# A change to a kernel

A Trainium2 kernel in raw Bass. Each change is traced through the code before it is run; then its result is given, and at the end why.

## The inputs

From the reference program:

~~~python
kernel_name = 'mk_audio_tower_d1_tok_audfeat512_r4_6cce78'
~~~

The reference program's inputs, by name, type and shape:

~~~text
x: float32 [64, 750, 128]
L0_tok_W: float32 [128, 2048]
L0_tok_b: float32 [128]
L0_attn_gamma: float32 [128]
L0_attn_beta: float32 [128]
L0_attn_wq1: float32 [512, 128]
L0_attn_wqd: float32 [512, 3]
L0_attn_wk1: float32 [512, 128]
L0_attn_wkd: float32 [512, 3]
L0_attn_wv1: float32 [512, 128]
L0_attn_wvd: float32 [512, 3]
L0_attn_wout: float32 [128, 512]
L0_ffn_gate_weight: float32 [16, 128]
L0_ffn_w1: float32 [16, 512, 128]
L0_ffn_w2: float32 [16, 128, 512]
~~~

## The kernel

This version passes the check below. Parts that the changes do not touch are left out, as marked.

~~~python
from contextlib import ExitStack
import concourse.bass as bass
from concourse import mybir
F32 = mybir.dt.float32
F32R = mybir.dt.float32r
BF16 = mybir.dt.bfloat16
I32 = mybir.dt.int32
U32 = mybir.dt.uint32
ALU = mybir.AluOpType
ACT = mybir.ActivationFunctionType
AXX = mybir.AxisListType.X
B, T, D = 64, 750, 128
P, S = 16, 8
NT = 93
MR = NT + 1
H, DH = 8, 64
E, F = 16, 512
EPS = 1e-5
GB = 4
NG = B // GB
GM = GB * MR
PIECE = 2 * GM
NPIECE = NG * GB
GT = GB * NT
QB = H * DH // 128
NBLK = 3 * QB
CAP = B * NT + 128
ROWS = E * CAP + 128
NTILE = (2 * B * NT + E * 127) // 128
FB = F // 128
ROUND, QUAD = 12, 4
FULL_AFTER = 11
EARLY = 36
NRE = 24
W1P = E * F // (2 * GB)
ESTRIDE = 32
FIRST = 8
EINV = 0.36787944117144233
C_IOTA, C_BASE, C_TILE, C_BLK, C_REP, C_END = 0, E, 2 * E, 2 * E + 1, 2 * E + 1 + GB, 2 * E + 1 + GB + 128
def build(nc, x, w_tok, b_tok, gamma, beta, wq, wk, wv, cq, ck, cv, w_out, w_gate, w1, w2,
          c_ident, c_bias, c_tri, c_misc, out):
    rows = nc.dram_tensor("expert_rows", [ROWS, D], F32, kind="Internal").ap()
    ctx = ExitStack()
    with ctx:
        def sb(name, shape, dt=F32):
            return ctx.enter_context(nc.sbuf_tensor(name, shape, dt))
        def sem(name):
            return ctx.enter_context(nc.semaphore(name))
        with ExitStack() as phase0:
            first_raw = {q: phase0.enter_context(nc.sbuf_tensor(f"x_first_raw{q}", [D, PIECE], F32)) for q in range(2, FIRST)}
            first_pair = {q: [phase0.enter_context(nc.sbuf_tensor(f"x_first_{part}{q}", [D, PIECE + 2], F32R))
# ... lines 52 to 121 left out
        NR, NX, NO = 6, 4, 2
        DOWN_COLS = 128 // ESTRIDE
        OUT_ROWS = ((0, 80), (80, NT))
        AHEAD = 3
# ... lines 126 to 130 left out
        NA = len(act_e)
# ... lines 132 to 135 left out
        with ExitStack() as phase1:
            def split_sb(name, shape):
                return tuple(phase1.enter_context(nc.sbuf_tensor(f"{name}_{part}", shape, F32R)) for part in ("hi", "lo"))
            x_hi, x_lo = zip(*(split_sb(f"x{u}", [D, PIECE + 2]) for u in range(2)))
            x_raw = [phase1.enter_context(nc.sbuf_tensor(f"x_raw{u}", [D, PIECE], F32)) for u in range(2)]
# ... lines 141 to 151 left out
        psTP = ctx.enter_context(nc.psum_tensor("psTP", [128, 4, 512], F32))
        psSO = ctx.enter_context(nc.psum_tensor("psSO", [128, 4, 512], F32))
        psTok, psP, psV = psTP[:, 0, :], [psTP[:, 1, :], psTP[:, 2, :]], psTP[:, 3, :]
        psS, psO = psSO[:, 0:2, :], psSO[:, 2:4, :]
        psMix = [psTP, psSO]
        psWout = psO[:NT, 0, 384:512]
        psLate = psP[1][:NT, 384:512]
# ... lines 159 to 168 left out
        def sums(t):
            if not isinstance(t, int) or t <= NG:
                return psS[:NT, :, 4 * NT:4 * NT + 4], psS[:NT, :, 4 * NT + 4:4 * NT + 8]
            bank = psTok if t == NG + 1 else psP[0]
            return tuple(bank[:NT, at:at + 8].rearrange("p (a h) -> p a h", a=2) for at in (496, 504))
        psOut = [psX4[:NT, :, :] for psX4 in psMix]
        psX = [psS[:, 0, :], psS[:, 1, :], psV, psTok]
        psUp = [psO[:, 0, :], psO[:, 1, :], psP[0], psP[1]]
        x_in = [sem(f"x_in{u}") for u in range(2)]
# ... lines 178 to 225 left out
        mean_zero, mix_mm, out_add = sem("mean_zero"), sem("mix_mm"), sem("out_add")
        out_done = [sem(f"out_done{p}") for p in range(2)]
        ACT_PIECES = {(0, 0): (4,), (0, 1): (5,), (0, 2): (6,), (0, 3): (7,), (1, 0): (), (1, 1): (), (1, 2): ()}
        POOL_PIECES = {(0, 0): (1, 2), (0, 1): (3, 4), (0, 2): (5,), (0, 3): (6,), (1, 0): (), (1, 1): (), (1, 2): (7,)}
        iota = misc[:NT, C_IOTA:C_IOTA + E]
        def heads(psum, width):
            return psum[:NT, :, 0:4 * width].rearrange("p a (h c) -> p a h c", c=width)
        def wait(eng, s, value):
            if isinstance(value, int) and value <= 0:
                return
            eng.wait_ge(s, value)
        passed = sem("passed")
        def raw(q):
            if isinstance(q, int) and 2 <= q < FIRST:
                return first_raw[q][:, :]
            return None
        def x_pair(q, u):
            if isinstance(q, int) and q in first_pair:
                return first_pair[q]
            return x_hi[u], x_lo[u]
        def wait_x(eng, t, s):
            q = t * GB + s
            if isinstance(q, int) and 2 <= q < FIRST:
                eng.wait_ge(x_first[q // 2], 32)
            elif isinstance(q, int) and q < 2:
                eng.wait_ge(x_in[q], 16)
            else:
                eng.wait_ge(x_in[s % 2], t * (16 * GB // 2) + (16 * (s // 2) + 16 - 16 * (FIRST // 2 - 1)))
        def ln_slot(t):
            return 1 if isinstance(t, int) and t <= 2 else 2
        def wait_apart(eng, s, value):
            wait(eng, s, value)
            if not isinstance(value, int):
                eng.sem_inc(passed, 1)
        class Stage:
            def more(self, t, s):
                return not isinstance(t, int) or t * GB + s + 1 < NPIECE
            def __init__(self, on):
                self.tok, self.norm, self.proj, self.attn, self.gate, self.scat = on
                self.last = self.gate
        def stages(t):
            return Stage([0 <= t - k < NG for k in range(6)])
        WARM = 18
        FULL = Stage([True] * 6)
        LOOP_FROM, LOOP_PAIRS = 6, (NG - 8) // 2
        LAST_T = NG + 4
        def run(eng, step):
            for t in range(LOOP_FROM):
                step(t, t % 2, stages(t))
            with eng.Fori(0, LOOP_PAIRS) as r:
                for t in range(LOOP_FROM, LOOP_FROM + 2):
                    step(r * 2 + t, t % 2, FULL)
            for t in range(LOOP_FROM + 2 * LOOP_PAIRS, LAST_T + 1):
                step(t, t % 2, stages(t))
# ... lines 280 to 285 left out
            def fetch(i, k):
                start = eng.value_load(tab[0:1, bass.ds(i, 1)], min_val=0, max_val=E * CAP)
                wait(eng, xs_tr, i - (NR - 1))
                eng.dma_start(xs[k][:, :], rows[bass.ds(start, 128), :]).then_inc(xs_in[k], 16)
# ... lines 290 to 294 left out
        def fetch_early(eng, first, count):
            if first == 0:
                eng.wait_ge(early_table, 1)
                for u in range(2):
                    eng.wait_ge(scattered[u], 16 * 2 * GB * ((FULL_AFTER + 1 - u) // 2))
            for i in range(first, first + count):
                start = eng.value_load(tab_e[0:1, i:i + 1], min_val=0, max_val=E * CAP)
                wait(eng, xs_tr, i - (NRE - 1))
                eng.dma_start(xsE[i % NRE][:, :], rows[bass.ds(start, 128), :]).then_inc(xs_early[i % NRE], 16)
        BY_ACT = (1, 3, 6, 8, 11)
        def copies(k):
            return k % ROUND in BY_ACT
        def run_tiles(eng, body):
            for k in range(ROUND):
                body(EARLY // ROUND, k)
            with eng.Fori(EARLY // ROUND + 1, NTILE // ROUND - 1) as r:
                for k in range(ROUND):
                    body(r, k)
            for k in range(ROUND):
                body(NTILE // ROUND - 1, k)
        def exists(i):
            return not isinstance(i, int) or i < NTILE
        def expert(eng, copy, i, k, done):
            table = tab_e if isinstance(i, int) and i < EARLY else tab
            at = eng.value_load(table[0:1, bass.ds(i + 128, 1)], min_val=0, max_val=(E - 1) * F)
            wait_apart(eng, up_mm, i - (NX - 1))
            copy(wtile[k % NX][:, :], w1s[:, bass.ds(at, F)]).then_inc(done, 1)
        def at(t, s, *slots):
            return isinstance(t, int) and (t - NG, s) in slots
        def late_slot(t, s):
            return at(t, s, (2, 0), (2, 1), (2, 2), (2, 3), (3, 0))
        LAST_QUADS = range(4, EARLY // QUAD)
        TABLE_QUAD = 4
        def copies_early(i):
            return i % ROUND in BY_ACT or 2 * QUAD <= i < 3 * QUAD
        ACT_EARLY = sum(copies_early(i) for i in range(EARLY))
        def tails(eng):
            for e in range(E):
                start = eng.value_load(taili[0:1, e:e + 1], min_val=0, max_val=E * CAP)
                eng.dma_start(rows[bass.ds(start, 128), :], zeros[:, :]).then_inc(tails_out, 16)
        def store(eng, part):
            lo, hi = OUT_ROWS[part]
            for g in range(NG):
                eng.wait_ge(out_add, g + 1)
                eng.dma_start(out[g * GB:(g + 1) * GB, lo:hi, :].rearrange("b t d -> t b d"),
                              resid[lo:hi, g * GB * D:(g + 1) * GB * D].rearrange("t (b d) -> t b d", d=D))\
                    .then_inc(out_done[part], 16)
            eng.wait_ge(out_done[part], 16 * NG)
        block = ctx.enter_context(nc.Block())
        @block.sync
        def _(sp):
            def load(q, u):
                sp.dma_start(x_raw[u][:, :], x[:, bass.ds(q * PIECE, PIECE)]).then_inc(x_in[u], 16)
            for u in range(2):
                load(u, u)
            for q in range(2, 4):
                sp.dma_start(raw(q), x[:, q * PIECE:(q + 1) * PIECE]).then_inc(x_first[q // 2], 16)
            def load_first(q):
                sp.dma_start(raw(q), x[:, q * PIECE:(q + 1) * PIECE]).then_inc(x_first[q // 2], 16)
            load_first(4)
            load_first(5)
            for dst, src in ((btok[:, :], b_tok), (ident[:, :], c_ident), (gam[:, :], gamma), (bet[:, :], beta),
                             (misc[:, :], c_misc)):
                sp.dma_start(dst, src).then_inc(small_in, 16)
            load_first(6)
            load_first(7)
            for dst, src in ((wqkv_raw[:, 0:QB, :], wq), (wqkv_raw[:, QB:2 * QB, :], wk), (wqkv_raw[:, 2 * QB:, :], wv),
                             (taps[:, 0:QB, :], cq), (taps[:, QB:2 * QB, :], ck), (taps[:, 2 * QB:, :], cv)):
                sp.dma_start(dst, src).then_inc(proj_w_in, 16)
            for q in range(FIRST, FIRST + 2):
                sp.wait_ge(x_lo_done, q - FIRST + 1)
                load(q, q % 2)
            for dst, src in ((bias32[:, :], c_bias), (tri32[:, :], c_tri), (wout[:, :, :], w_out), (wgate[:, :], w_gate)):
                sp.dma_start(dst, src).then_inc(attn_w_in, 16)
            with sp.Fori(FIRST // 2, NPIECE // 2 - 1) as r:
                for u in range(2):
                    sp.wait_ge(x_lo_done, r * 2 + (u + 1))
                    load(r * 2 + (u + 2), u)
            sp.wait_ge(tap_mm, NPIECE)
            sp.dma_start(w2s[0][:, :, :], w2[:, 0, :, :]).then_inc(late_w_in, 16)
            sp.wait_ge(zeros_ready, 1)
            sp.dma_start(rows[E * CAP:ROWS, :], zeros[:, :]).then_inc(zero_tile_out, 16)
            fetch_early(sp, 0, NRE)
            sp.wait_ge(proj_mm, NG * NBLK)
            for j in range(1, FB):
                sp.dma_start(w2s[j][:, :, :], w2[:, j, :, :]).then_inc(late_w_in, 16)
            fetch_early(sp, NRE, EARLY - NRE)
            sp.wait_ge(tail_ready, 1)
            tails(sp)
            fetch_tiles(sp, 0)
            store(sp, 0)
        @block.tensor
        def _(pe):
            def split_product(dst, w_hi, w_lo, x_hi, x_lo, start, stop):
                nc.tensor.matmul(dst, w_hi, x_hi, start=start, stop=False)
                nc.tensor.matmul(dst, w_hi, x_lo, start=False, stop=False)
                return nc.tensor.matmul(dst, w_lo, x_hi, start=False, stop=stop)
# ... lines 392 to 437 left out
            def weights_ready_early(i):
                by_act = sum(copies_early(q) for q in range(i + 1))
                if copies_early(i):
                    pe.wait_ge(w_act_ready, by_act)
                else:
                    pe.wait_ge(w_dve_ready, i + 1 - by_act)
            def weights_ready(r, k):
                by_act = sum(copies(q) for q in range(k + 1))
                r = r - EARLY // ROUND
                if copies(k):
                    pe.wait_ge(w_act_ready, r * len(BY_ACT) + (ACT_EARLY + by_act))
                else:
                    pe.wait_ge(w_dve_ready, r * (ROUND - len(BY_ACT)) + (EARLY - ACT_EARLY + k + 1 - by_act))
            def turn_quad(q):
                wait(pe, xs_evac, QUAD * q)
                for c in range(QUAD):
                    i = q * QUAD + c
                    pe.wait_ge(xs_early[i % NRE], 16 * (i // NRE + 1))
                    nc.tensor.transpose(psTok[:, c * 128:(c + 1) * 128], xsE[i % NRE][:, :], ident[:, :]).then_inc(xs_tr, 1)
# ... lines 457 to 469 left out
            def scores(t, u, s, n):
# ... lines 471 to 478 left out
                for a in range(2):
                    nc.tensor.matmul(psS[:NT, a, 0:4 * NT], ident16[:NT, :NT], bias[:, a, :],
                                     start=True, stop=False, skip_group_check=True)
                for hh in range(4):
                    for a in range(2):
                        lo = 64 * a
                        mm = nc.tensor.matmul(psS[:NT, a, hh * NT:(hh + 1) * NT],
                                              qkv[1 - u][lo:lo + 64, hh, s, :], qkv[1 - u][lo:lo + 64, QB + hh, s, :],
                                              start=False, stop=True, skip_group_check=True)
# ... lines 488 to 497 left out
                for a in range(2):
                    for hh in range(4):
                        mm = nc.tensor.transpose(psPT[a][:, hh * NT:(hh + 1) * NT], prob[:, a, hh, :], ident[:NT, :NT])
                    mm.then_inc(p_tr, 1)
            def turn_values(t, u, f, s, n):
                if s == 0:
                    pe.wait_ge(conv_done, (t - 2) * NBLK)
                wait(pe, p_evac, n * 2)
                for j in range(QB):
                    mm = nc.tensor.transpose(psV[:NT, j * 128:(j + 1) * 128],
                                             qkv[1 - u][:, 2 * QB + j, s, :], ident[:, :])
                mm.then_inc(v_tr, 1)
            def weigh(s, n):
                pe.wait_ge(p_evac, n * 2)
                pe.wait_ge(v_evac, n)
                for hh in range(4):
                    for a in range(2):
                        mm = nc.tensor.matmul(psO[64 * a:64 * a + 64, 0, hh * NT:(hh + 1) * NT],
                                              vrow[(s + 1) % 2][:, 2 * hh + a, :], probT[:, a, hh, :],
                                              start=True, stop=True)
                mm.then_inc(pv_mm, 1)
            pe.wait_ge(zeros_ready, 1)
            def zero_products(dst, count):
                for _ in range(count):
                    nc.tensor.matmul(dst[:, 0:128], zeros[:, :], zeros[:, :], start=True, stop=True)
            zero_products(psV, WARM)
            def out_product(n, dst):
                pe.wait_ge(a_evac, n)
                if dst is psLate:
                    pe.wait_ge(res_add, n - 1)
                for j in range(QB):
                    mm = nc.tensor.matmul(dst, attnT[:, j, :], wout[:, j, :],
                                          start=(j == 0), stop=(j == QB - 1))
                mm.then_inc(out_mm, 1)
            def step(t, u, f):
                for s in range(GB):
                    n = (t - 3) * GB + s
                    prev = f.attn and s > 0 or f.last and s == 0
                    if at(t, s, (3, 0)):
                        turn_quad(0)
                        out_product(n - 1, psLate)
                    if at(t, s, (3, 1)):
                        up_quad(1, 0, 2)
                        turn_quad(2)
                        up_quad(1, 2, 2)
                    if f.attn:
                        scores(t, u, s, n)
                    if prev:
                        turn_prob(t, f, s, n)
                    if f.norm and s == 3:
                        wait(pe, xn_ready, t)
                        wait(pe, conv_done, (t - 2) * NBLK + 9)
                        for b in range(GB):
                            mm = nc.tensor.transpose(psP[1][:, b * NT:(b + 1) * NT], xn[:, b, :], ident[:NT, :NT])
                        mm.then_inc(xnT_tr, 1)
                    if f.norm and s == 0:
                        wait(pe, tok_evac, t)
                        if isinstance(t, int) and t == 1:
                            pe.wait_ge(small_in, 16 * 5)
                        wait(pe, conv_done, (t - 2) * NBLK)
                        for b in range(GB):
                            mm = nc.tensor.transpose(psP[0][:NT, b * D:(b + 1) * D], tokT[:, b * NT:(b + 1) * NT],
                                                     ident[:, :])
                        mm.then_inc(tok_tr, 1)
                    if f.proj:
                        proj(t, u, f, 3 * s)
                    if f.gate and s == 2:
                        wait(pe, hn_ready, t - 3)
                        wait(pe, base_done, t - 4)
                        wait(pe, rw_done, t - 4)
                        for b in range(GB):
                            mm = nc.tensor.transpose(psHn[:, b * NT:(b + 1) * NT], hn[u][:, b, :],
                                                     ident[:NT, :NT])
                        mm.then_inc(hnT_tr, 1)
                    if at(t, s, (3, 2)):
                        up_quad(2, 0, 1)
                    if f.tok:
                        tok_taps(t, s, 0, 1)
                    if at(t, s, (2, 2), (2, 3)):
                        out_product(n - 1, psLate)
                    if at(t, s, (3, 0)):
                        up_quad(0, 0, 1)
                    if prev:
                        weigh(s, n)
                    if at(t, s, (3, 0)):
                        up_quad(0, 1, 1)
                    if at(t, s, (3, 3)):
                        up_quad(2, 1, 1)
                        turn_quad(3)
                        up_quad(2, 2, 1)
                    if f.proj:
                        proj(t, u, f, 3 * s + 1)
                    if f.attn:
                        turn_values(t, u, f, s, n)
                    if f.tok:
                        tok_taps(t, s, 1, 1)
                    if f.gate and s == 3:
                        wait(pe, mask_done, t - 3)
                        wait(pe, pos_done, t - 4)
                        nc.tensor.matmul(psRank[:, :], tri[:, :], mask[:, :], start=True, stop=False)
                        for b in range(GB - 1):
                            later = mask[:, b * E:(b + 1) * E].unsqueeze(1).broadcast_to([NT, GB - 1 - b, E])
                            nc.tensor.matmul(psRank[:, (b + 1) * E:].rearrange("p (b e) -> p b e", e=E), ones16[:, :NT], later,
                                             start=False, stop=(b == GB - 2))
                        for b in range(GB):
                            mm = nc.tensor.matmul(psTot, ones16[:, :], mask[:, b * E:(b + 1) * E],
                                                  start=(b == 0), stop=(b == GB - 1))
                        mm.then_inc(rank_mm, 1)
                        if at(t, s, (3, 3)):
                            up_quad(2, 3, 1)
                    if f.tok:
                        tok_taps(t, s, 2, 1)
                    if f.proj:
                        proj(t, u, f, 3 * s + 2)
                    if prev and not at(t, s, (2, 1), (2, 2), (2, 3)):
                        out_product(n, psWout)
                    if at(t, s, (3, 0)):
                        turn_quad(1)
                        up_quad(0, 2, 2)
                    if at(t, s, (4, 0)):
                        up_quad(3, 0, 2)
                    if f.tok:
                        tok_taps(t, s, 3, 1)
                    if f.gate and s == 2:
                        wait(pe, hnT_evac, t - 3)
                        for b in range(GB):
                            mm = nc.tensor.matmul(psGate[:, b * E:(b + 1) * E], hnT[:, b * NT:(b + 1) * NT],
                                                  wgate[:, :], start=True, stop=True)
                        mm.then_inc(gate_mm, 1)
                    if f.scat and s == 0:
                        wait(pe, rw_done, t - 4)
                        wait(pe, v_evac, n + 1 if f.attn else B)
                        nc.tensor.transpose(psRT, rw[:, :, :].rearrange("p b e -> p (b e)"),
                                            ident[:NT, :NT]).then_inc(rwT_tr, 1)
                    if isinstance(t, int) and t == NG and s == 1:
                        pe.wait_ge(early_tcol, 1)
                        for c in range(2):
                            mm = nc.tensor.matmul(psTok[0:1, c * 128:(c + 1) * 128], tcol_e[:, c:c + 1], ident[:, :],
                                                  start=True, stop=True)
                        mm.then_inc(early_mm, 1)
            run(pe, step)
            def turn(r, k):
                i = r * ROUND + k
                pe.wait_ge(xs_in[k % NR], (r - EARLY // ROUND) * (16 * ROUND // NR) + (16 * (k // NR) + 16))
                wait(pe, xs_evac, i - (NX - 1))
                nc.tensor.transpose(psX[k % NX][:, 0:128], xs[k % NR][:, :], ident[:, :]).then_inc(xs_tr, 1)
            def up(r, k):
                i = r * ROUND + k
                weights_ready(r, k)
                pe.wait_ge(xs_evac, i + 1)
                wait(pe, silu_done, i - (NX - 1))
                for j in range(FB):
                    mm = nc.tensor.matmul(psUp[k % NX][:, j * 128:(j + 1) * 128], wtile[k % NX][:, j * 128:(j + 1) * 128],
                                          xsT[k % NX][:, :], start=True, stop=True)
                mm.then_inc(up_mm, 1)
            def tile(r, k):
                if exists(r * ROUND + (k + AHEAD)):
                    turn(r, k + AHEAD)
                up(r, k)
            turn_quad(4)
            up_quad(3, 2, 2)
            for q in LAST_QUADS:
                up_quad(q, 0, 2)
                if q + 1 in LAST_QUADS:
                    turn_quad(q + 1)
                else:
                    pe.wait_ge(table_ready, 1)
                    for k in range(AHEAD):
                        turn(EARLY // ROUND, k)
                up_quad(q, 2, 2)
                if q == TABLE_QUAD:
                    pe.wait_ge(tcol_ready, 4)
                    pe.wait_ge(rwT_evac, NG)
                    for c in range(2):
                        mm = nc.tensor.matmul(psV[0:1, c * 128:(c + 1) * 128], tcol[:, c:c + 1], ident[:, :],
                                              start=True, stop=True)
                    mm.then_inc(table_mm, 1)
            run_tiles(pe, tile)
            pe.wait_ge(xs_evac, NTILE)
            zero_products(psS[:, 0, :], 6)
            pe.wait_ge(tile_sum, NTILE)
            for j in range(FB):
                mm = nc.tensor.transpose(psTok[:NTILE, j * 128:(j + 1) * 128], part[:, :, j], ident[:, :])
            mm.then_inc(part_tr, 1)
            zero_products(psS[:, 0, :], 3)
            pe.wait_ge(part_evac, 1)
            for j in range(FB):
                mm = nc.tensor.matmul(psV[:, j * E:(j + 1) * E], partT[:NTILE, j * 128:(j + 1) * 128],
                                      owner[:NTILE, :], start=True, stop=True)
            mm.then_inc(sum_mm, 1)
            pe.wait_ge(mean_ready, 1)
            pe.wait_ge(late_w_in, 16 * FB)
            for q in range(E // DOWN_COLS):
                for j in range(FB):
                    for c in range(DOWN_COLS):
                        e = q * DOWN_COLS + c
                        mm = nc.tensor.matmul(psTok[c * ESTRIDE:(c + 1) * ESTRIDE, 0:D],
                                              mean[:, j, e * ESTRIDE:(e + 1) * ESTRIDE], w2s[j][:, e, :],
                                              start=(q == 0 and j == 0), stop=(q == E // DOWN_COLS - 1 and j == FB - 1))
            mm.then_inc(down_mm, 1)
            pe.wait_ge(y_evac, 1)
            nc.tensor.matmul(psV[:, 128:256], misc[:, C_REP:C_REP + 128], ysb[:, :], start=True,
                             stop=True).then_inc(y_rep, 1)
            pe.wait_ge(ymix_ready, 1)
            def mix(g, u):
                wait(pe, out_add, g - (NO - 1))
                for b in range(GB):
                    mm = nc.tensor.matmul(psOut[u][:, b, 0:D], rwT[b * ESTRIDE:(b + 1) * ESTRIDE, g * NT:(g + 1) * NT],
                                          ymix[b * ESTRIDE:(b + 1) * ESTRIDE, :], start=True, stop=True)
                mm.then_inc(mix_mm, 1)
            for g in range(NG):
                mix(g, g % NO)
        @block.scalar
        def _(ac):
            for s in range(GB):
                ac.dma_start(wtok_raw[:, s, :, :], w_tok[:, s, :, :]).then_inc(tok_w_in[s], 16)
            def high(q, u):
                src = raw(q)
                if src is None:
                    wait(ac, tap_mm, q - 1)
                    src = x_raw[u][:, :]
                nc.scalar.activation(x_pair(q, u)[0][:, 0:PIECE], src, ACT.Copy).then_inc(x_hi_done, 1)
            def tap2(t, u, k):
                wait(ac, proj_mm, (t - 2) * NBLK + (k + 1))
                if k == 0 and isinstance(t, int) and t == 2:
                    ac.wait_ge(taps_ready, 1)
                    ac.wait_ge(wqkv_lo_done, 1)
                nc.scalar.activation(qkv[u][:, k, :, :], psP[(k + 1) % 2][:, 0:GT].rearrange("p (b n) -> p b n", n=NT),
                                     ACT.Copy, scale=taps[:, k, 2:3]).then_inc(tap2_done, 1)
            ac.wait_ge(x_in[0], 16)
            high(0, 0)
            for s in range(GB):
                ac.wait_ge(tok_w_in[s], 16)
                nc.scalar.activation(wtok_hi[:, s, :, :], wtok_raw[:, s, :, :], ACT.Copy).then_inc(wtok_hi_done, 1)
                if s == 0:
                    ac.wait_ge(x_in[1], 16)
                    high(1, 1)
                if s >= 2:
                    wait_x(ac, 0, s)
                    high(s, s % 2)
            def normalise(g, rstd, shift, dst, s_shift, s_done):
                wait_apart(ac, s_shift, g + 1)
                for b in range(GB):
                    i = nc.scalar.activation(dst[:, b, :], resid[:, bass.ds(g * (GB * D) + b * D, D)], ACT.Identity,
                                             bias=shift[:, b:b + 1], scale=rstd[:, b:b + 1])
                i.then_inc(s_done, 1)
            def attn_copy(n):
                ac.wait_ge(pv_mm, n)
                wait(ac, out_mm, n - 1)
                nc.scalar.activation(attnT[:, :, :].rearrange("p j n -> p (j n)"), psO[:, 0, 0:GT],
                                     ACT.Copy).then_inc(a_evac, 1)
            def exponentials(t, a):
                den, _ = sums(t)
                for hh in range(4):
                    i = nc.scalar.activation(prob[:, a, hh, :], psS[:NT, a, hh * NT:(hh + 1) * NT], ACT.Exp,
                                             bias=rmin[:, a, hh:hh + 1], scale=-1.0,
                                             accum_out=den[:, a, hh:hh + 1])
                i.then_inc(exp_done, 1)
            def quad_copy(q):
                ac.wait_ge(xs_tr, QUAD * (q + 1))
                wait(ac, up_mm, QUAD * (q - 1))
                nc.scalar.activation(xsQ[q % 2][:, :], psTok[:, :], ACT.Copy).then_inc(xs_evac, QUAD)
            def silu_quad(q, first, count):
                for c in range(first, first + count):
                    i = q * QUAD + c
                    ac.wait_ge(up_mm, i + 1)
                    wait(ac, tile_sum, i - (NA - 1))
                    nc.scalar.activation(act_e[i % NA][:, :], psP[i % 2][:, :], ACT.Silu).then_inc(silu_done, 1)
                    if copies_early(i + NX) if i + NX < EARLY else copies(i + NX):
                        expert(ac, lambda d, w: nc.scalar.activation(d, w, ACT.Copy), i + NX, i + NX, w_act_ready)
            def step(t, u, f):
                for s in range(GB):
                    n = (t - 3) * GB + s
                    prev = f.attn and s > 0 or f.last and s == 0
                    if isinstance(t, int) and (t, s) in ACT_PIECES:
                        for piece in ACT_PIECES[t, s]:
                            wait_x(ac, 0, piece)
                            high(piece, piece % 2)
                    elif f.tok and f.more(t, s):
                        wait_x(ac, t, s + 1)
                        high(t * GB + (s + 1), (s + 1) % 2)
                    if at(t, s, (3, 0)):
                        quad_copy(0)
                    if prev:
                        wait(ac, pv_mm, n - 1)
                        for a in range(1 if late_slot(t, s) else 2):
                            ac.wait_ge(p_tr, n * 2 - 1 + a)
                            nc.scalar.activation(probT[:, a, :, :].rearrange("p h n -> p (h n)"), psPT[a],
                                                 ACT.Copy).then_inc(p_evac, 1)
                    if f.norm and s == 0:
                        wait(ac, tok_tr, t)
                        nc.scalar.activation(resid[:, bass.ds((t - 1) * (GB * D), GB * D)], psP[0][:NT, :],
                                             ACT.Copy).then_inc(res_evac, 1)
                    if f.norm and s == 3:
                        wait(ac, xnT_tr, t)
                        wait(ac, xnT_lo_done, t - 1)
                        nc.scalar.activation(xnT[:, :], psP[1][:, 0:GT], ACT.Identity, bias=bet[:, 0:1],
                                             scale=gam[:, 0:1]).then_inc(xnT_evac, 1)
                    if f.proj:
                        tap2(t, u, 3 * s)
                    if f.attn:
                        ac.wait_ge(min_done, n + 1)
                        wait(ac, p_tr, n * 2)
                        exponentials(t, 1)
                    if at(t, s, (3, 0)):
                        for k in range(NX):
                            if copies_early(k):
                                expert(ac, lambda d, w: nc.scalar.activation(d, w, ACT.Copy), k, k, w_act_ready)
                    if prev and not at(t, s, (2, 1), (2, 2), (2, 3)):
                        attn_copy(n)
                    if at(t, s, (3, 2)):
                        silu_quad(1, 2, 1)
                    if f.gate and s == 2:
                        wait(ac, hnT_tr, t - 3)
                        nc.scalar.activation(hnT[:, :], psHn, ACT.Copy).then_inc(hnT_evac, 1)
                    if at(t, s, (3, 0)):
                        silu_quad(0, 0, 2)
                        quad_copy(1)
                        silu_quad(0, 2, 2)
                    if at(t, s, (3, 1)):
                        silu_quad(1, 0, 2)
                        quad_copy(2)
                    if at(t, s, (3, 2)):
                        silu_quad(1, 3, 1)
                        silu_quad(2, 0, 1)
                    if at(t, s, (3, 3)):
                        silu_quad(2, 1, 1)
                        quad_copy(3)
                        silu_quad(2, 2, 2)
                    if at(t, s, (4, 0)):
                        silu_quad(3, 0, 2)
                    if f.proj:
                        tap2(t, u, 3 * s + 1)
                    if f.attn:
                        exponentials(t, 0)
                    if at(t, s, (2, 1), (2, 2), (2, 3)):
                        attn_copy(n)
                    if f.attn:
                        ac.wait_ge(v_tr, n + 1)
                        wait(ac, pv_mm, n - 1)
                        nc.scalar.activation(vrow[s % 2][:, :, :].rearrange("p h d -> p (h d)"), psV[:NT, :], ACT.Copy)\
                            .then_inc(v_evac, 1)
                    if f.proj:
                        tap2(t, u, 3 * s + 2)
                    if at(t, s, (2, 3)):
                        ac.wait_ge(early_table, 1)
                        ac.wait_ge(expert_w_in, 16 * 2 * GB)
                        ac.wait_ge(v_tr, (NG - 1) * GB)
                        ac.wait_ge(s_mm, (NG - 1) * GB)
                    if f.norm and s == 3:
                        wait(ac, xnT_evac, t)
                        nc.scalar.activation(xnT_hi[1 - u][:, :], xnT[:, :], ACT.Copy).then_inc(xnT_hi_done, 1)
                    if f.gate and s == 3 and not at(t, s, (3, 3)):
                        wait(ac, gap_done, t - 3)
                        nc.scalar.activation(egap[:, :], gap[:, :], ACT.Exp, scale=-1.0).then_inc(egap_done, 1)
                    if isinstance(t, int) and t == 1 and s == 1:
                        ac.wait_ge(proj_w_in, 16 * 6)
                        nc.scalar.activation(wqkv_hi[:, :, :], wqkv_raw[:, :, :], ACT.Copy).then_inc(wqkv_hi_done, 1)
                    if f.gate and s == 1:
                        wait(ac, scattered[u], (t - u - 4) * (16 * GB))
                        normalise(t - 4, rstd2, shift2, hn[u], ln2_shift, hn_ready)
                    if f.norm and s == ln_slot(t):
                        normalise(t - 1, rstd, shift, xn, ln_shift, xn_ready)
                    if isinstance(t, int) and t == 0 and s == GB - 1:
                        ac.wait_ge(small_in, 16 * 5)
                    if f.tok and s == GB - 1:
                        wait(ac, tap_mm, t * GB + GB)
                        wait(ac, tok_tr, t)
                        nc.scalar.activation(tokT[:, :].rearrange("p (b n) -> p b n", n=NT),
                                             psTok[:, 0:GM].rearrange("p (b n) -> p b n", n=MR)[:, :, 0:NT], ACT.Identity,
                                             bias=btok[:, 0:1]).then_inc(tok_evac, 1)
                    if f.scat and s == 0:
                        wait(ac, rwT_tr, t - 4)
                        nc.scalar.activation(rwT[:, bass.ds((t - 5) * NT, NT)], psRT, ACT.Copy).then_inc(rwT_evac, 1)
            run(ac, step)
            def silu(i, k):
                ac.wait_ge(up_mm, i + 1)
                wait(ac, tile_sum, i - (NX - 1))
                nc.scalar.activation(act[k][:, :], psUp[k][:, :], ACT.Silu).then_inc(silu_done, 1)
            def xs_copy(i, k):
                ac.wait_ge(xs_tr, i + 1)
                wait(ac, up_mm, i - (NX - 1))
                nc.scalar.activation(xsT[k][:, :], psX[k][:, 0:128], ACT.Copy).then_inc(xs_evac, 1)
            def tile(r, k):
                i = r * ROUND + k
                if exists(i + AHEAD):
                    xs_copy(i + AHEAD, (k + AHEAD) % NX)
                silu(i, k % NX)
                if exists(i + NX) and copies(k + NX):
                    expert(ac, lambda d, w: nc.scalar.activation(d, w, ACT.Copy), i + NX, k + NX, w_act_ready)
            quad_copy(4)
            silu_quad(3, 2, 2)
            for q in LAST_QUADS:
                if q == LAST_QUADS[-1]:
                    ac.wait_ge(table_ready, 1)
                silu_quad(q, 0, 2)
                if q + 1 in LAST_QUADS:
                    quad_copy(q + 1)
                    silu_quad(q, 2, 2)
            xs_copy(EARLY, 0)
            xs_copy(EARLY + 1, 1)
            silu_quad(LAST_QUADS[-1], 2, 1)
            xs_copy(EARLY + 2, 2)
            silu_quad(LAST_QUADS[-1], 3, 1)
            run_tiles(ac, tile)
            store(ac, 1)
        @block.vector
        def _(dve):
            nc.vector.memset(zeros[:, :], 0.0).then_inc(zeros_ready, 1)
            nc.vector.memset(rw[:, :, :], 0.0).then_inc(rwzero_ready, 1)
            dve.wait_ge(zeros_ready, 1)
            for buf in x_hi + x_lo:
                nc.vector.tensor_copy(buf[:, PIECE:PIECE + 2], zeros[:, 0:2]).then_inc(pads_ready, 1)
# ... lines 911 to 921 left out
            def conv(t, u, k):
                src = psP[(k + 1) % 2][:, 0:GT].rearrange("p (b n) -> p b n", n=NT)
                dst = qkv[u][:, k, :, :]
                wait(dve, tap2_done, (t - 2) * NBLK + (k + 1))
                nc.vector.scalar_tensor_tensor(dst[:, :, 1:NT], src[:, :, 0:NT - 1], taps[:, k, 1:2], dst[:, :, 1:NT],
                                               ALU.mult, ALU.add).then_inc(tap1_done, 1)
                wait(dve, tap1_done, (t - 2) * NBLK + (k + 1))
                nc.vector.scalar_tensor_tensor(dst[:, :, 2:NT], src[:, :, 0:NT - 2], taps[:, k, 0:1], dst[:, :, 2:NT],
                                               ALU.mult, ALU.add).then_inc(conv_done, 1)
            def residual(n, src):
                dve.wait_ge(out_mm, n)
                res = resid[:, bass.ds((n - 1) * D, D)]
                nc.vector.tensor_tensor(res, src, res, ALU.add).then_inc(res_add, 1)
            def stats(g, stat, mv, s_stat, s_mv):
                for b in range(GB):
                    i = nc.vector.bn_stats(stat[:, b, :], resid[:, bass.ds(g * (GB * D) + b * D, D)])
                i.then_inc(s_stat, 1)
                wait_apart(dve, s_stat, g + 1)
                for b in range(GB):
                    i = nc.vector.bn_aggr(mv[:, b, :], stat[:, b, :])
                i.then_inc(s_mv, 1)
            early = [0]
            def early_link(ins):
                early[0] += 1
                ins.then_inc(early_step, 1)
                dve.wait_ge(early_step, early[0])
# ... lines 948 to 976 left out
            def tile_total(i, src):
                wait_apart(dve, silu_done, i + 1)
                nc.vector.tensor_reduce(part[:, bass.ds(i, 1), :].rearrange("p i j -> p (i j)"),
                                        src[:, :].rearrange("p (j n) -> p j n", n=128), AXX, ALU.add)\
                    .then_inc(tile_sum, 1)
            def first_weights():
                dve.wait_ge(expert_w_in, 16 * 2 * GB)
                dve.wait_ge(v_tr, (NG - 1) * GB)
                for k in range(NX):
                    if not copies_early(k):
                        expert(dve, nc.vector.tensor_copy, k, k, w_dve_ready)
            def sum_quad(q, first=0, count=QUAD):
                for c in range(first, first + count):
                    i = q * QUAD + c
                    if not (copies_early(i + NX) if i + NX < EARLY else copies(i + NX)):
                        expert(dve, nc.vector.tensor_copy, i + NX, i + NX, w_dve_ready)
                    tile_total(i, act_e[i % NA])
            def step(t, u, f):
                for s in range(GB):
# ... lines 996 to 998 left out
                    if f.attn:
                        dve.wait_ge(s_mm, n + 1)
                        nc.vector.tensor_reduce(rmin[:, :, :], heads(psS, NT), AXX, ALU.min).then_inc(min_done, 1)
                    if at(t, s, (3, 0)):
                        residual(n - 1, psLate)
# ... lines 1004 to 1067 left out
            def route(g):
                wait(dve, gate_mm, g + 1)
                nc.vector.tensor_copy(logit[:, :, :].rearrange("p b e -> p (b e)"), psGate).then_inc(logit_copy, 1)
                wait_apart(dve, logit_copy, g + 1)
                for b in range(GB):
                    i = nc.vector.max(top[:, b, :], logit[:, b, :])
                i.then_inc(top_done, 1)
                wait_apart(dve, top_done, g + 1)
                for b in range(GB):
                    i = nc.vector.max_index(topi[:, b, :], top[:, b, :], logit[:, b, :])
                i.then_inc(topi_done, 1)
                nc.vector.tensor_reduce(gap[:, :], top[:, :, 0:2], AXX, ALU.subtract).then_inc(gap_done, 1)
            def choose(g):
                wait(dve, topi_done, g + 1)
                nc.vector.tensor_copy(idxf, topi[:, :, 0:2].rearrange("p b k -> p k b")).then_inc(idxf_done, 1)
                wait(dve, idxf_done, g + 1)
                nc.vector.tensor_tensor(hot[:, :, :], iota.unsqueeze(1).broadcast_to([NT, 2 * GB, E]),
                                        idxf.rearrange("p k b -> p (k b)").unsqueeze(2)
                                        .broadcast_to([NT, 2 * GB, E]), ALU.is_equal).then_inc(hot_done, 1)
                wait(dve, hot_done, g + 1)
                with nc.allow_low_precision(reason="sums of zeros and ones"):
                    nc.vector.tensor_reduce(mask[:, :], hot[:, :, :].rearrange("p (k b) e -> p (b e) k", k=2), AXX, ALU.add)\
                        .then_inc(mask_done, 1)
            def rank(g, u):
                wait(dve, rank_mm, g + 1)
                was = base[u]
                nc.vector.tensor_tensor(psRank.rearrange("p (b e) -> p b e", e=E),
                                        psRank.rearrange("p (b e) -> p b e", e=E),
                                        was[:NT, :].unsqueeze(1).broadcast_to([NT, GB, E]), ALU.add)\
                    .then_inc(pos_done, 1)
                nc.vector.tensor_tensor(base[1 - u][:, :], was[:, :], psTot, ALU.add).then_inc(base_done, 1)
# ... lines 1099 to 1125 left out
            def link(ins):
                steps[0] += 1
                ins.then_inc(dve_step, 1)
                dve.wait_ge(dve_step, steps[0])
# ... lines 1130 to 1172 left out
            def tile(r, k):
                i = r * ROUND + k
                tile_total(i, act[k % NX])
                if exists(i + NX) and not copies(k + NX):
                    expert(dve, nc.vector.tensor_copy, i + NX, k + NX, w_dve_ready)
# ... lines 1178 to 1189 left out
            for g in range(NG):
                dve.wait_ge(mix_mm, g + 1)
                res = resid[:, g * GB * D:(g + 1) * GB * D]
                res = res.rearrange("t (b d) -> t b d", d=D)
                nc.vector.tensor_tensor(res, psOut[g % NO][:, :, 0:D], res, ALU.add).then_inc(out_add, 1)
        @block.gpsimd
        def _(pool):
            def low(q, u):
                pool.wait_ge(x_hi_done, q + 1)
                src = x_raw[u][:, :] if raw(q) is None else raw(q)
                hi, lo = x_pair(q, u)
                nc.gpsimd.tensor_tensor(lo[:, 0:PIECE], src, hi[:, 0:PIECE].bitcast(F32), ALU.subtract)\
                    .then_inc(x_lo_done, 1)
            def constants():
                pool.wait_ge(small_in, 16 * 5)
                pool.wait_ge(attn_w_in, 16 * 4)
                nc.gpsimd.tensor_copy(bias[:, :, :].rearrange("p a n -> p (a n)"), bias32[:, :]).then_inc(bias_cast, 1)
                nc.gpsimd.tensor_copy(ident16[:, :], ident[:, :]).then_inc(bias_cast, 1)
                nc.gpsimd.tensor_copy(tri[:, :], tri32[:, :]).then_inc(bias_cast, 1)
                nc.gpsimd.memset(ones16[:, :], 1.0).then_inc(bias_cast, 1)
# ... lines 1210 to 1213 left out
            def token_norm(t):
                wait_apart(pool, ln_mv, t)
                nc.gpsimd.tensor_scalar(veps[:, :], mv[:, :, 1], 1.0 + EPS, EPS * EPS, ALU.mult, ALU.add)\
                    .then_inc(ln_veps, 1)
                nc.gpsimd.tensor_scalar(nmean[:, :], mv[:, :, 0], -1.0, 0.0, ALU.mult, ALU.add)\
                    .then_inc(ln_nmean, 1)
                wait(pool, ln_veps, t)
                nc.gpsimd.tensor_tensor(rstd[:, :], veps[:, :], half[:, :], ALU.pow).then_inc(ln_rstd, 1)
                wait(pool, ln_rstd, t)
                wait(pool, ln_nmean, t)
                nc.gpsimd.tensor_tensor(shift[:, :], nmean[:, :], rstd[:, :], ALU.mult).then_inc(ln_shift, 1)
# ... lines 1225 to 1270 left out
            def scatter(g, u, first, count):
                if first == 0:
                    wait_apart(pool, slot_done, g + 1)
                for c in range(first, first + count):
                    nc.gpsimd.indirect_dma_start(
                        rows, bass.IndirectOffsetOnAxis(slot[1 - u][:, c:c + 1], 0), hn[1 - u][:, c % GB, :], None)\
                        .then_inc(scattered[1 - u], 16)
# ... lines 1278 to 1280 left out
def kernel(**inputs):
# ... lines 1282 to 1287 left out
    def w(name):
        return np.asarray(inputs[name])
    def blocks(a):
        return a.T.reshape(D, QB, 128)
    def tapcols(a):
        return a.reshape(QB, 128, 3).transpose(1, 0, 2)
# ... lines 1294 to 1320 left out
    for name, a in data.items():
        a = np.ascontiguousarray(a)
        arrays[f"in_{name}"] = a
        args.append(nc.dram_tensor(f"in_{name}", a.shape, mybir.dt.from_np(a.dtype), kind="ExternalInput").ap())
    args.append(nc.dram_tensor("out_0", (B, NT, D), F32, kind="ExternalOutput").ap())
# ... lines 1326 to 1329 left out
~~~

## The check

Each version is built for the chip and then run in the instruction-level simulator with its race detector on. The run must end, and the outputs must be finite and agree with the reference within bounds. A version can fail by a data race, a semaphore race, a deadlock, NaN or inf, wrong values, a read of memory that it has not written, or a refusal by the build. The simulator fills memory that was never written with NaN and refuses most reads of bytes that still belong to an earlier tile.

## Change 1, to the kernel above

~~~diff
--- before.py
+++ after.py
@@ -707,6 +707,7 @@
                 mm.then_inc(mix_mm, 1)
             for g in range(NG):
                 mix(g, g % NO)
+                zero_products((psTP, psSO)[g % NO][:, 0, 256:384], 2)
         @block.scalar
         def _(ac):
             for s in range(GB):
~~~

### Trace

1. The single hunk is in the tensor block's final loop. After each `mix(g, g % NO)` it adds `zero_products((psTP, psSO)[g % NO][:, 0, 256:384], 2)`. This is two matmuls `dst[:, 0:128] = zeros.T @ zeros` with `start=True, stop=True`, no wait and no `then_inc`. It touches PSUM bank 0 of `psTP` (even g) or bank 0 of `psSO` (odd g), and reads SBUF `zeros`. No semaphore count changes.

2. Operands. NG = 64 // 4 = 16, NO = 2, D = 128. The slice `[:, 0, 256:384]` is [128, 128] fp32, and `dst[:, 0:128]` takes all of it: bytes 1024 to 1535 of a 2 KiB bank, partitions 0 to 127. That is one bank with 128 columns, inside the 512 limit. TensorE writes PSUM and reads SBUF, so both are legal. No memory is added.

3. Is `zeros` written before the read? `nc.vector.memset(zeros[:, :], 0.0).then_inc(zeros_ready, 1)` writes it, and `pe.wait_ge(zeros_ready, 1)` stands before the first `zero_products`. No printed line rewrites it. That wait closes the question.

4. What else lives in that bank? `psMix = [psTP, psSO]` and `psOut = [psX4[:NT, :, :] for psX4 in psMix]`. `mix` writes `psOut[u][:, b, 0:D]` for b = 0..3: banks 0 to 3 of the tensor, columns 0:128, partitions 0 to 92. The new write goes to the same tensor as `psOut[g % NO]`, bank 0, columns 256:384. The bytes are disjoint from the b = 0 result, but the bank is the same, and the partitions cover all four quadrants.

5. Do the cleared written-bits damage the result? `start=True` clears the bits over bank 0, and the data stays. Every `mix` matmul has `start=True, stop=True` and nothing accumulates afterwards. Columns 0:128 keep their values, so the sums themselves are untouched by this mechanism.

6. Who reads bank 0, and on what signal? The last matmul of `mix` (b = 3) carries `mm.then_inc(mix_mm, 1)`. VectorE runs `dve.wait_ge(mix_mm, g + 1)` and then `nc.vector.tensor_tensor(res, psOut[g % NO][:, :, 0:D], res, ALU.add).then_inc(out_add, 1)`. That read covers banks 0 to 3 of the same tensor, partitions 0 to 92, which are quadrants 0 to 2.

7. Trips by hand.
- g = 0: the wait value is 0 − 1 = −1 and is skipped. Four matmuls fill `psTP` banks 0 to 3 and `mix_mm` becomes 1. VectorE is released to read `psTP` bank 0. The next two PE instructions write `psTP` bank 0, columns 256:384, with no wait.
- g = 1: the wait value is 0 and is skipped. `mix_mm` becomes 2, VectorE may read `psSO` bank 0, and the zero products write `psSO` bank 0.
- g = 8: `wait(pe, out_add, 7)` covers the reads for g ≤ 6. `mix_mm` becomes 9, and the zero products write `psTP` bank 0 while read 8 is free to run.
- g = 15: the wait is `out_add` ≥ 14, `mix_mm` becomes 16, the zero products write `psSO` bank 0, and no later `mix_mm` increment covers them.

8. Does anything order zero products g against read g? Before the read: `mix_mm` reaches g + 1 on the matmul in front of the zero products, so their completion is not included. After the read: that needs `out_add` ≥ g + 1 on the PE, but the last PE wait is `out_add` ≥ g − 1. Neither direction holds on any trip. The Trainium skill, page "PSUM — Partial Sum Buffer", states that a TensorE write and a VectorE read on one bank and quadrant collide even at disjoint columns, and that PSUM is to be guarded by bank rather than by address. Here they share bank 0 and quadrants 0 to 2.

9. Neighbours on the PE. The b = 0 matmul in `mix` takes `rwT[0:32]` (row tile 0) into bank 0, and the zero products use all 128 rows into the same bank with no wait between them. This is a second possible hazard of smaller weight than step 8. Read g − 2 of the same tensor is covered by `wait(pe, out_add, g - (NO - 1))`. Earlier users of these banks are handled partly in lines 1130 to 1189, which are left out.

10. Semaphores. No increment or wait is added or moved, and the new matmuls block on nothing, so no deadlock or semaphore race arises.

11. Weighing. The build should accept the operands, and the values in columns 0:128 stay right. The unordered pair from step 8 exists on every schedule, first at g = 0 on `psTP` bank 0. A pass would need the detector to compare bytes only and ignore banks, whereas the check counts a bank conflict as a race. The forecast is a PSUM bank conflict between the new matmuls and VectorE's `tensor_tensor` read.

Verdict before the run: it fails with a data race (chance of passing: 10 in 100).

### Result

The version failed with a data race.

~~~text
PsumBankConflict: PSUM bank conflict (core 0): DVE READ(psTP) and the earlier PE WRITE(psTP) both use PSUM bank 0, partitions 0-31, and nothing orders them: the earlier instruction is PE instruction #4570 and engine DVE is only synchronized with PE instructions through #4568.
Prior Instruction I-5202 :  PE Matmult out=[dt.float32@psTP_set+256:[[2048, 128], [1, 128]]] in=[dt.float32@zeros_set:[[128, 128], [1, 128]], dt.float32@zeros_set:[[128, 128], [1, 128]]] start_tensor_calc=True stop_tensor_calc=True tile_size=(128, 128) tile_position=(0, 0) 
Current Instruction I-10723 : DVE TensorTensor wait:S[mix_mm]>=1 out=[dt.float32@resid_set:[[8192, 93], [1, 512]]] in=[dt.float32@psTP_set:[[2048, 93], [512, 4], [1, 128]], dt.float32@resid_set:[[8192, 93], [1, 512]]] op=AluOpType.add  update:S[out_add]++1
~~~

## Trying a fix

Step 8 found this. I-5202 is a zero product of g = 0, PE #4570, on `psTP` bank 0; `mix_mm` >= 1 covers PE only through #4568. The products need completion before `mix_mm` and a start after read g - 2; only inside `mix`, after its wait, are both given.

~~~diff
--- before.py
+++ after.py
@@ -702,4 +702,5 @@
             def mix(g, u):
                 wait(pe, out_add, g - (NO - 1))
+                zero_products(psMix[u][:, 0, 256:384], 2)
                 for b in range(GB):
                     mm = nc.tensor.matmul(psOut[u][:, b, 0:D], rwT[b * ESTRIDE:(b + 1) * ESTRIDE, g * NT:(g + 1) * NT],
@@ -708,5 +709,4 @@
             for g in range(NG):
                 mix(g, g % NO)
-                zero_products((psTP, psSO)[g % NO][:, 0, 256:384], 2)
         @block.scalar
         def _(ac):
~~~

Products g now follow `out_add` >= g - 1, so read g - 2 of that tensor is over, and precede the `mix_mm` increment that releases read g. For g = 0 and 1 the waits on `part_evac`, `y_evac` and `xs_evac` cover the printed earlier uses. The remaining risk is 128-row products ahead of the 32-row matmul in bank 0, but `scores` already mixes row tiles in a bank. No count changes, so a pass is likely. Chance of passing: 92 in 100.

The patched version passed the check.

The run confirms that the bank conflict is gone, and the patch cures it; the patched version was not run on a chip. The try says "only inside `mix`", yet a wait for `out_add` >= g + 1 at the old place would also order the pair. The increments of `part_evac` and `y_evac` stand in left-out lines. Given up: no filler follows the last group, and each group's `mix_mm` comes behind two products.

## Why change 1 failed

The deciding rule is that of the Trainium skill, page "PSUM — Partial Sum Buffer": two engines in one bank and quadrant must be ordered, whatever the columns. Before the change, `mix_mm` followed every write of trip g, and `wait(pe, out_add, g - (NO - 1))` held those writes until read g − 2 had finished. On a chip, an overlap would give `PSUM_COLLISION`, status 1004 and mostly wrong data for the reader.

The trace in hindsight. The forecast was right, and step 8 decided it. The message confirms the first trip and settles the doubt of step 11: the detector checks banks, not bytes alone. The second hazard of step 9 is not in the message. In the patched version that pair remains: the full-array zero products now stand directly ahead of the row tile 0 matmul in the same bank, in queue order alone. The check passed it, and its effect on a chip is not shown. Step 9 also pointed to left-out lines for earlier users of the banks, and the verdict did not rest on them. Of the range that it names as left out, lines 1173 to 1177 are printed: they are VectorE's `tile`.

To carry over. When filler matmuls are added behind the matmul that carries the semaphore increment, check whether their output shares a PSUM bank and quadrant with what that increment releases to another engine. Where it does, the two accesses must be ordered by a semaphore. Unused columns of the same bank do not separate them.
